# A change to a kernel

A Trainium2 kernel in raw Bass. Each change is traced through the code before it is run; then its result is given, and at the end why.

## The inputs

From the reference program:

~~~python
kernel_name = 'mk_flamingo_gated_d2_seqx_r4_1c288c'
~~~

The reference program's inputs, by name, type and shape:

~~~text
x: float32 [2, 512, 256]
ctx_768: float32 [2, 1024, 192]
mask_BxS2_bk0: bool [2, 1024]
g_xattn: float32 [2]
g_ffn: float32 [2]
L0_xattn_ln_x_g: float32 [192]
L0_xattn_ln_x_b: float32 [192]
L0_xattn_ln_l_g: float32 [256]
L0_xattn_ln_l_b: float32 [256]
L0_xattn_qn_g: float32 [64]
L0_xattn_kn_g: float32 [64]
L0_xattn_Wq: float32 [256, 256]
L0_xattn_Wkv: float32 [512, 192]
L0_xattn_Wlkv: float32 [512, 256]
L0_xattn_Wo: float32 [256, 256]
L0_xattn_bo: float32 [256]
L0_ffn_k0: bool [512, 1024]
L0_ffn_k1: bool [1024, 1024]
L0_ffn_k2: bool [1024, 256]
L0_ffn_s0: float32 []
L0_ffn_s1: float32 []
L0_ffn_s2: float32 []
L1_xattn_Wq: float32 [256, 1024]
L1_xattn_Wk: float32 [192, 1024]
L1_xattn_Wv: float32 [192, 1024]
L1_xattn_Wo: float32 [1024, 256]
L1_xattn_bo: float32 [256]
L1_ffn_gate_w: float32 [16, 256]
L1_ffn_gate_bias: float32 [16]
L1_ffn_w1: float32 [16, 192, 256]
L1_ffn_w2: float32 [16, 256, 192]
L1_ffn_w3: float32 [16, 192, 256]
L1_ffn_ws1: float32 [192, 256]
L1_ffn_ws2: float32 [256, 192]
L1_ffn_ws3: float32 [192, 256]
~~~

## The kernel

This version passes the check below. Parts that the changes do not touch are left out, as marked.

~~~python
from contextlib import ExitStack
import concourse.bass as bass
from concourse import mybir
from concourse.alu_op_type import AluOpType as ALU
F32 = mybir.dt.float32
F32R = mybir.dt.float32r
U8 = mybir.dt.uint8
U32 = mybir.dt.uint32
ACT = mybir.ActivationFunctionType
AX = mybir.AxisListType
P = 128
NB, S, D = 2, 512, 256
KT = D // P
TT = S // P
NCTX, DC = 1024, 192
DC1 = DC - P
CT = NCTX // P
DH = 64
NK0 = NCTX + S
NK1 = NCTX
HG = 4
NG1 = 1024 // DH // HG
UNITS = 16
BLOCKS = UNITS // 2
FF = 1024
MT = FF // P
E, EI = 16, 192
ET = 26
LN_EPS = 1e-5
SCALE = DH ** -0.5
BIG = 3.0e38
PROJ_BANKS = [0, 1, 3, 4, 0, 1, 3, 4, 2, 5, 3, 4, 2, 5]
AHEAD_F3, AHEAD_Y, AHEAD_G = 2, 4, 4
FIRST_ORDER = [2, 3, 4, 5, 6, 7, 8, 9, 10, 11, 12, 13, 0, 1]
FIRST_BANKS = [0, 1, 2, 3, 0, 1, 2, 3, 0, 1, 2, 3, 2, 3]
CTX_BANKS = [3, 4, 2, 5]
LN_BANKS = [(0, 1), (6, 7)]
# ... lines 38 to 41 left out
WE_COLS = 768
CHUNK = 1024
R_LN, R_W, R_XC = 0, 4096, 10240
R_AT = 2048
R_ATT0 = 14336
R_ATT1 = 18432
R_COLS = 40960
CONST = ["ln_x_g0", "ln_x_g1", "ln_x_b0", "ln_x_b1", "ln_l_g0", "ln_l_g1", "ln_l_b0", "ln_l_b1",
         "qn", "kn", "s0", "s1", "s2", "gx0", "gx1", "gf0", "gf1"]
NC_ = len(CONST)
def build(nc, x_d, ctx_d, ctxT_d, mask_d, cst_d, bo_d, gbias_d, w0_d, k0_d, k1_d, k2_d, w1_d, gw_d, we_d,
          eye_d, ones_d, iota_d, out_d, comb_d):
    with ExitStack() as stack:
        program(nc, stack, x_d, ctx_d, ctxT_d, mask_d, cst_d, bo_d, gbias_d, w0_d, k0_d, k1_d, k2_d, w1_d,
                gw_d, we_d, eye_d, ones_d, iota_d, out_d, comb_d)
def program(nc, stack, x_d, ctx_d, ctxT_d, mask_d, cst_d, bo_d, gbias_d, w0_d, k0_d, k1_d, k2_d, w1_d,
            gw_d, we_d, eye_d, ones_d, iota_d, out_d, comb_d):
    def sb(name, shape, dt=F32):
        return stack.enter_context(nc.sbuf_tensor(name, shape, dt))
    def sem(name):
        return stack.enter_context(nc.semaphore(name))
    R = sb("R", [P, R_COLS], F32R)
# ... lines 64 to 75 left out
    FA = sb("FA", [P, 4096])
    FB = sb("FB", [P, 2816])
# ... lines 78 to 80 left out
    LNH0 = R[:, R_LN:R_LN + 1024].rearrange("p (k n) -> p k n", k=KT)
    LNL0 = R[:, R_LN + 1024:R_LN + 2048].rearrange("p (k n) -> p k n", k=KT)
    LNH = R[:, R_LN:R_LN + 2048].rearrange("p (k n) -> p k n", k=KT)
    LNL = R[:, R_LN + 2048:R_LN + 4096].rearrange("p (k n) -> p k n", k=KT)
    XC0 = [R[:, R_XC + 2048 * j:R_XC + 2048 * (j + 1)].rearrange("p (k n) -> p k n", k=2) for j in range(2)]
    XC1 = [R[:, R_XC + 4096 * j:R_XC + 4096 * (j + 1)].rearrange("p (k n) -> p k n", k=2) for j in range(2)]
    zero = R[:, 9728:9728 + P]
    WH = R[:, R_W:R_W + W0_COLS]
    WL = R[:, R_W + W0_COLS:R_W + 2 * W0_COLS]
    xn = [FA[:, 1536 + D * t:1536 + D * (t + 1)] for t in range(TT)]
    late0 = [FA[:, 2048 + D * t:2048 + D * (t + 1)] for t in range(TT)]
    late1 = [FA[:, 2048:2304], FA[:, 2304:2560], FA[:, 3584:3840], FA[:, 3840:4096]]
    early = [wst[:, 1536:1792], wst[:, 1792:2048], xs[:, 0:256], xs[:, 256:512]]
    ctx_v = [buf[:, 0:CT * DC].rearrange("p (t n) -> p t n", t=CT) for buf in (FA, wst)]
    ctx_aff = [[FB[:, 1792 + 512 * kt:2304 + 512 * kt] for kt in range(2)],
               [FA[:, 1024 + 512 * kt:1536 + 512 * kt] for kt in range(2)]]
    PS = stack.enter_context(nc.psum_tensor("PS", [P, 8, 512], F32))
    class Attention:
        def __init__(self, layer):
            self.layer = layer
            nk = NK0 if layer == 0 else NK1
            self.nk, self.kt, self.ng, self.nb = nk, nk // P, nk // 512, nk // 512
            at = R_ATT0 if layer == 0 else R_ATT1
            def take(cols):
                nonlocal at
                at += cols
                return R[:, at - cols:at]
            self.q = take(HG * 512).rearrange("p (j n) -> p j n", j=HG)
            self.k = take(HG * nk).rearrange("p (j n) -> p j n", j=HG)
            self.q_lo = (take(1024) if layer == 1 else R[:, R_AT:R_AT + 1024]).rearrange("p (j n) -> p j n", j=2)
            self.v = take(self.kt * 512).rearrange("p (t h c) -> p t h c", h=HG, c=P)
            self.pt = [take(2 * self.kt * 256).rearrange("p (r t n) -> p r t n", r=2, t=self.kt) for _ in range(2)]
            if layer == 1:
                self.at = [[take(1024).rearrange("p (j n) -> p j n", j=2) for _ in range(2)]] * NB
            else:
                self.at = [[R[:, at_b + 1024 * j:at_b + 1024 * (j + 1)].rearrange("p (j n) -> p j n", j=2)
                            for j in range(2)] for at_b in (R_AT, R_XC)]
            self.probs = FA[:, 0:2 * nk].rearrange("p (r n) -> p r n", r=2)
            self.tmp = FA[:, 3072:3584].rearrange("p (r n) -> p r n", r=2)
            self.wo = (W0 if layer == 0 else W1)["wo"]
            self.score = [PS[:, 3 * r:3 * r + self.nb, :].rearrange("p b n -> p (b n)") for r in range(2)]
        def turn(self, u, g_):
            if g_ == 0:
                return PS[:, 6, :]
            return PS[:, 2, :] if self.layer == 1 else PS[:, 3 * (u % 2) + g_, :]
    L0, L1 = Attention(0), Attention(1)
    halves = [(slice(0, DH), slice(DH, P)), (slice(DH, P), slice(0, DH))]
    def key_block(i):
        return (i, slice(0, 512)) if i < 2 else ((i - 2) // 3, slice((i - 2) % 3 * 512, (i - 2) % 3 * 512 + 512))
    def key_low(eng, i, h):
        (rows, other), (p, cols) = halves[h], key_block(i)
        lo = L0.q_lo[rows, p, cols] if i < 2 else L0.k[other, 2 * p + h, cols]
        hi = (L0.q if i < 2 else L0.k)[rows, 2 * p + h, cols]
        return eng.tensor_tensor(lo, FA[rows, 512 * i:512 * i + 512], hi.bitcast(F32), ALU.subtract)
# ... lines 135 to 154 left out
    RT = FB[:, 2048:2816]
# ... lines 156 to 166 left out
    s = {n: sem(n) for n in names}
    def first(eng, name, value):
        if not isinstance(value, int) or value > 0:
            eng.wait_ge(s[name], value)
    class Steps:
        def __init__(self, eng, name):
            self.eng, self.sem, self.base, self.n = eng, s[name], 0, 0
        def __call__(self, ins):
            self.n += 1
            ins.then_inc(self.sem, 1)
        def wait(self):
            self.eng.wait_ge(self.sem, self.base + self.n)
    mm = nc.tensor.matmul
    eye_ap = eye[:, :]
    def three(pairs):
        out = []
        for (ah, al), (bh, bl) in pairs:
            out += [(ah, bh), (al, bh), (ah, bl)]
        return out
    def group(out, passes, skip=False):
        for n, (a, b) in enumerate(passes):
            last = mm(out, a, b, start=(n == 0), stop=(n == len(passes) - 1), skip_group_check=skip)
        return last
    def wcol(layer, name, kt, width, a, b):
        off = (W0 if layer == 0 else W1)[name] + kt * width
        return off + a, off + b
    def wpair(layer, name, kt, width, a, b, rows=P):
        lo, hi = wcol(layer, name, kt, width, a, b)
        return WH[0:rows, lo:hi], WL[0:rows, lo:hi]
    def context_passes(layer, name, width, a, b, xc, c, z, weights_first):
        w0, w1 = wpair(layer, name, 0, width, a, b), wpair(layer, name, 1, width, a, b)
        x0 = tuple(xc[j][:, 0, c:z] for j in range(2))
        pairs = [(w0[0], x0[0]), (w0[1], x0[0]), (w0[0], x0[1]),
                 (w1[0], xc[0][:, 1, c:z]), (w1[0][0:DC1], xc[1][0:DC1, 1, c:z])]
        return pairs if weights_first else [(x_, w) for w, x_ in pairs]
    block = stack.enter_context(nc.Block())
    @block.sync
    def _(sp):
# ... lines 205 to 226 left out
        sp.dma_start(bo[:, :], bo_d[1:2, :].partition_broadcast(P)).then_inc(s["bo_in"], 16)
        sp.wait_ge(s["turned"], 2 * UNITS * L0.ng)
        sp.wait_ge(s["o_sum"], 2 * BLOCKS)
        sp.dma_start(k0b, k0_d.rearrange("(k p) n -> p k n", p=P)).then_inc(s["k0_in"], 16)
        sp.wait_ge(s["ln_turned"], NB + 1)
# ... lines 232 to 234 left out
        def context_load(c):
            kt, h = c // 2, c % 2
            for to in ((0,) if kt == 0 else (0, DC1)):
                rows = P if kt == 0 else DC1
                sp.dma_start(FB[to:to + rows, 1024 * h:1024 * h + 1024],
                             ctxT_d[kt * P:kt * P + rows, h * 1024:h * 1024 + 1024]).then_inc(s[f"ctxT_in{h}"], 16)
        def ffn_load(m):
            sp.dma_start(k12b[:, m % 2, 0:FF], k1_d[m]).then_inc(s[f"k1_in{m % 2}"], 16)
            sp.dma_start(k12b[:, m % 2, FF:FF + D], k2_d[m]).then_inc(s[f"k1_in{m % 2}"], 16)
# ... lines 244 to 270 left out
        def comb_load(row, r, name):
            for half in range(2):
                sp.dma_start(comb[64 * half:64 * half + 64, r, :],
                             comb_d[bass.ds(row + half, 1), :].partition_broadcast(64).rearrange("q o n -> q (o n)")
                             ).then_inc(s[name], 16)
# ... lines 276 to 290 left out
    def _(pool):
        step = Steps(pool, "pool_step")
        g = nc.gpsimd
        def split(hi, lo, src):
            step(g.tensor_scalar(hi, src, 1.0, 0.0, ALU.mult, ALU.add))
            step.wait()
            return g.tensor_tensor(lo, src, hi.bitcast(F32), ALU.subtract)
        def stack_low(c, n):
            return g.tensor_scalar(WH[DC1:P, c:c + n], WL[DC1:P, c:c + n].bitcast(F32), 1.0, 0.0, ALU.mult, ALU.add)
        def copy_queries(L, C, count):
            name = "qk0_hi" if L.layer == 0 else "pj_hi"
            pool.wait_ge(s[name], count)
            for slot in range(HG):
                rows, other = halves[slot % 2]
                pool.sem_inc(s["pool_free"], 1)
                g.tensor_scalar(L.q[other, slot, :], L.q[rows, slot, :].bitcast(F32), 1.0, 0.0, ALU.mult,
                                ALU.add).then_inc(s["q_twice"], 1)
                pool.wait_ge(s["q_twice"], HG * C + slot + 1)
            pool.sem_inc(s["pool_free"], 1)
# ... lines 310 to 320 left out
        for b in range(NB):
# ... lines 322 to 332 left out
            for i in range(8):
                pool.wait_ge(s["qk0_hi"], 8 * b + i + 1)
                key_low(g, i, 1).then_inc(s["qk0_lo_pool"], 1)
                pool.wait_ge(s["qk0_lo_pool"], 8 * b + i + 1)
        pool.wait_ge(s["at_lo"], 4)
        pool.wait_ge(s["wo_done"], 4)
# ... lines 339 to 416 left out
    def _(pe):
        def ln_turn(n, banks, tokens=xn):
            pe.wait_ge(s["ln_xn"], n)
            for kt in range(KT):
                for t in range(TT):
                    last = nc.tensor.transpose(PS[:, banks[kt], t * P:t * P + P], tokens[t][:, kt * P:kt * P + P], eye_ap)
            last.then_inc(s["ln_turned"], 1)
        def scores(L, C, u, n):
            U0 = UNITS * C
            G0 = L.ng * UNITS * C if L.layer == 0 else 32 * C + 32
            p, h, qt = u // 8, (u // 2) % 2, ((u // 4) % 2) * 2 + u % 2
            rows = slice(DH * h, DH * h + DH)
            if n == 0:
                first(pe, "expd", U0 + u - 1)
            elif L.layer == 0 and u >= 2:
                pe.wait_ge(s["p_lo"], G0 + L.ng * (u - 2) + n + 1)
            tok, keys = slice(qt * P, qt * P + P), slice(n * 512, n * 512 + 512)
            last = group(L.score[u % 2][:, keys],
                         [(L.q[:, 2 * p + h, tok], L.k[:, 2 * p + h, keys]),
                          (L.q_lo[rows, p, tok], L.k[rows, 2 * p + h, keys])])
            if n == L.nb - 1:
                last.then_inc(s["scored"], 1)
            elif n == 1:
                last.then_inc(s["scored_context"], 1)
        def attention(L, b, C, filler=None):
            U0, K0 = UNITS * C, BLOCKS * C
            G0 = L.ng * UNITS * C if L.layer == 0 else 32 * C + 32
            def turn(u, g_):
                G = G0 + L.ng * u + g_
                if g_ == 0:
                    pe.wait_ge(s["expd"], U0 + u + 1)
                if L.layer == 1 or g_ == 0:
                    first(pe, "p_lo", G - L.ng + 1)
                out = L.turn(u, g_)
                for i in range(4):
                    c = (4 * g_ + i) * P
                    last = nc.tensor.transpose(out[:, i * P:i * P + P], L.probs[:, u % 2, c:c + P], eye_ap)
                last.then_inc(s["turned"], 1)
            def values(k, half):
                hd = 2 * (k // 4) + k % 2
                if half == 0:
                    pe.wait_ge(s["p_lo"], G0 + L.ng * (2 * k + 2))
                    first(pe, "o_sum", K0 + k)
                n = L.kt // 2
                for kt in range(half * n, half * n + n):
                    for j in range(2):
                        last = mm(PS[:, 7, 0:256], L.v[:, kt, hd, :], L.pt[j][:, k % 2, kt, :],
                                  start=(kt == 0 and j == 0), stop=(kt == L.kt - 1 and j == 1))
                if half == 1:
                    last.then_inc(s["pv_done"], 1)
            if L.layer == 0:
                pe.wait_ge(s["q_twice"], HG * C + HG)
                for u in (0, 1):
                    for n in range(L.nb):
                        scores(L, C, u, n)
            first(pe, "x_att", 2 * C - 1)
            for u in range(UNITS + 2):
                if u < UNITS:
                    for g_ in range(L.ng):
                        turn(u, g_)
                if u + 2 < UNITS:
                    scores(L, C, u + 2, 0)
                    if L.layer == 1:
                        scores(L, C, u + 2, 1)
                elif filler:
                    filler(u)
                if u == 2:
                    first(pe, "x_att", 2 * C)
                if u >= 2:
                    values(u // 2 - 1, u % 2)
                if u + 2 < UNITS and L.layer == 0:
                    scores(L, C, u + 2, 1)
                    scores(L, C, u + 2, 2)
        def out_rows(C):
            pe.wait_ge(s["rspread"], 2 * C + 2)
            for p in range(2):
                for qt in range(TT):
                    c = 512 * p + P * qt
                    last = mm(PS[:, 2 + 3 * p, qt * P:qt * P + P], FA[:, c:c + P], eye_ap, start=True, stop=True)
                last.then_inc(s["rbc"], 1)
        def out_project(L, b, C):
            pe.wait_ge(s["at_lo"], 2 * C + 2)
            for w in range(2):
                for e in range(2):
                    tt = 2 * w + e
                    pairs = [(tuple(L.at[b][j][:, p, tt * P:tt * P + P] for j in range(2)),
                              (WH[:, L.wo + p * D:L.wo + p * D + D], WL[:, L.wo + p * D:L.wo + p * D + D]))
                             for p in range(2)]
                    last = group(PS[:, 6 + w, e * D:e * D + D], three(pairs))
                last.then_inc(s["wo_done"], 1)
        pe.wait_ge(s["cst_in"], 80)
        def context_turn(b, gg):
            pe.wait_ge(s["cx_xn"], b + 1)
            for kt in range(2):
                rows = P if kt == 0 else DC1
                for t in range(4):
                    last = nc.tensor.transpose(PS[0:rows, CTX_BANKS[2 * gg + kt], t * P:t * P + P],
                                               ctx_v[b][:, 4 * gg + t, kt * P:kt * P + rows], eye_ap)
                last.then_inc(s["cx_turned"], 1)
# ... lines 516 to 518 left out
        for b in range(NB):
# ... lines 520 to 523 left out
            def square_sums(i):
                pe.wait_ge(s["qk0_sq"], 8 * b + i + 1)
                for tt in range(TT):
                    last = mm(PS[:, 4, i * 8 + tt * 2:i * 8 + tt * 2 + 2],
                              FB[:, 1792 + 512 * (i % 2) + tt * P:1792 + 512 * (i % 2) + tt * P + P],
                              half_ones[:, :], start=True, stop=True)
                last.then_inc(s["qk0_ss"], 1)
# ... lines 531 to 546 left out
            def value_tile(t):
                if t >= 3:
                    pe.wait_ge(s["v0_lo"], 12 * b + t - 2)
                if t < CT:
                    passes = context_passes(0, "kv", 512, 256, 512, XC0, t * P, t * P + P, False)
                else:
                    c = (t - CT) * P
                    passes = three([((LNH0[:, kt, c:c + P], LNL0[:, kt, c:c + P]), wpair(0, "lkv", kt, 512, 256, 512))
                                    for kt in range(KT)])
                group(PS[:, 5 + t % 3, 0:256], passes).then_inc(s["v0_done"], 1)
            for t in range(3):
                value_tile(t)
            for i in range(8):
                if i >= 4:
                    pe.wait_ge(s["qk0_scaled"], 8 * b + i - 3)
                pe.wait_ge(s["qk0_spread"], 8 * b + i + 1)
                for tt in range(TT):
                    c = 1792 + 512 * (i % 2) + tt * P
                    last = mm(PS[:, i % 4, tt * P:tt * P + P], FB[:, c:c + P], eye_ap, start=True, stop=True)
                last.then_inc(s["qk0_rb"], 1)
                value_tile(3 + i)
            value_tile(11)
            pe.wait_ge(s["qk0_lo"], 8 * b + 8)
            pe.wait_ge(s["qk0_lo_pool"], 8 * b + 8)
            pe.wait_ge(s["v0_lo"], 12 * b + 12)
            attention(L0, b, b)
            pe.wait_ge(s["expd"], UNITS * (b + 1))
            pe.wait_ge(s["p_lo"], L0.ng * UNITS * (b + 1))
            ln_turn(2 * NB + b if b == 0 else 2 * NB + 1, LN_BANKS[0], early)
            if b == 0:
                context_turn(1, 0)
            out_rows(b)
            if b == 0:
                pe.wait_ge(s["at_norm"], 2)
                context_turn(1, 1)
            out_project(L0, b, b)
        pe.wait_ge(s["fw0_ready"], KT)
        for j in range(2 * MT):
            h, m = j // MT, j % MT
            if j == 4:
                pe.wait_ge(s["x_att"], 4)
                ln_turn(2 * NB + 2, LN_BANKS[1])
            if m == 0:
                pe.wait_ge(s["ln_lo"], 2 * NB + 2 * (h + 1))
            if j >= 4:
                pe.wait_ge(s["f_act"], j - 3)
            passes = [(fw0[:, kt, m * P:m * P + P], X[:, kt, h * 512:h * 512 + 512])
                      for kt in range(KT) for X in (LNH, LNL)]
            group(PS[:, j % 4, :], passes).then_inc(s["f1_done"], 1)
        pe.wait_ge(s["zeroed"], 1)
        for w in range(4):
            last = mm(PS[:, 4 + w, :], zero, LNH[:, 0, 0:512], start=True, stop=False, skip_group_check=True)
        pe.wait_ge(s["f_lo"], 2 * MT)
        def ffn2(j, m, r, h):
            if h == 0:
                pe.wait_ge(s["fw1_ready"], m + 1)
            pe.wait_ge(s["f_act"], 2 * MT + j - 3)
            passes = [(fw1[:, r, kt, :], X[:, kt, h * 512:h * 512 + 512]) for kt in range(MT) for X in h1]
            group(PS[:, (2 * r + h) % 4, :], passes).then_inc(s["f2_done"], 1)
        def ffn3(j, r, h):
            pe.wait_ge(s["f_lo"], 2 * MT + j + 1)
            for tt in range(TT):
                T = TT * h + tt
                for part in range(2):
                    last = mm(PS[:, 4 + T // 2, (T % 2) * D:(T % 2) * D + D], fh2[:, h, part, tt * P:tt * P + P],
                              fw2[:, r, :], start=False, stop=False, skip_group_check=True)
            last.then_inc(s["f3_done"], 1)
# ... lines 614 to 640 left out
        def router(b):
            pe.wait_ge(s["ln_lo"], 6 * NB + 2 * (b + 1))
            for t in range(TT * b, TT * b + TT):
                c = t * P
                passes = three([((LNH[:, kt, c:c + P], LNL[:, kt, c:c + P]), (gw[0][:, kt, :], gw[1][:, kt, :]))
                                for kt in range(KT)])
                last = group(PS[:, 3, t * E:t * E + E], passes)
            last.then_inc(s["gate_done"], 1)
        def heads(g_, more):
            for b in range(NB):
                C = 2 * g_ + b + 2
                nxt = b == 0 or more
                J1 = 28 * g_ + 14 * (b + 1)
                def next_projections(u):
                    if u < UNITS - 1 or u > UNITS:
                        return
                    if u == UNITS - 1 and b == 1:
                        pe.wait_ge(s["w1q_split"], g_ + 2)
                    pe.wait_ge(s["expd"], UNITS * C + u)
                    project(1 - b, J1, range(2) if u == UNITS - 1 else range(2, 4))
                attention(L1, b, C, next_projections if nxt else None)
                if nxt:
                    project(1 - b, J1, range(4, 6))
                else:
                    pe.wait_ge(s["expd"], UNITS * C + UNITS)
                    ln_turn(4 * NB + 1, LN_BANKS[0], late0)
                out_rows(C)
# ... lines 668 to 680 left out
        def first_scores(C, J1, u):
            if u == 0:
                pe.wait_ge(s["q_twice"], HG * C + HG)
            pe.wait_ge(s["pj_lo"], J1 + (14 if u else 6))
            for n in range(L1.nb):
                scores(L1, C, u, n)
# ... lines 687 to 703 left out
        def zero_banks(w):
            return mm(PS[:, w, :], zero, LNH[:, 0, 0:512], start=True, stop=False, skip_group_check=True)
        def gate_up(j, tile, r, h):
            if h == 0:
                pe.wait_ge(s["e_split_in"], tile + 1)
            first(pe, "e_full", j - 1)
            for part in (1, 0):
                c = part * 256
                pairs = [((ew[r][0][:, c + kt * P:c + kt * P + P], ew[r][1][:, c + kt * P:c + kt * P + P]),
                          (LNH[:, kt, h * 512:h * 512 + 512], LNL[:, kt, h * 512:h * 512 + 512]))
                         for kt in range(KT)]
                group(PS[:, 2 * h + part, :], three(pairs)).then_inc(s["g_done" if part == 0 else "u_done"], 1)
        def down(j, tile, r, h):
            if h == 0:
                pe.wait_ge(s["e_split_out"], tile + 1)
            pe.wait_ge(s["e_lo"], j + 1)
            for tt in range(TT):
                T = TT * h + tt
                for a, w in three([((eh[:, h, 0, tt * P:tt * P + P], eh[:, h, 1, tt * P:tt * P + P]),
                                    (ew[r][0][:, 512:768], ew[r][1][:, 512:768]))]):
                    last = mm(PS[:, 4 + T // 2, (T % 2) * D:(T % 2) * D + D], a, w,
                              start=False, stop=False, skip_group_check=True)
            last.then_inc(s["e_y"], 1)
# ... lines 727 to 761 left out
    def _(act):
        a_ = nc.scalar.activation
        col = {n: cst[:, i:i + 1] for i, n in enumerate(CONST)}
        def ln_root(n, cols=TT):
            act.wait_ge(s["ln_var"], n)
            a_(rstd[:, 8:8 + cols], rstd[:, 0:cols], ACT.Sqrt).then_inc(s["ln_std"], 1)
        def ln_split(n, b, dst):
            act.wait_ge(s["ln_turned"], n)
            for kt in range(KT):
                a_(dst[:, kt, b * S:b * S + S], PS[:, LN_BANKS[b][kt], :], ACT.Copy).then_inc(s["ln_hi"], 1)
        def exp(L, C, u):
            U0 = UNITS * C
            G0 = L.ng * UNITS * C if L.layer == 0 else 32 * C + 32
            if u == 0:
                first(act, "rsum", C)
                first(act, "rbc", 2 * C)
            act.wait_ge(s["maxed"], U0 + u + 1)
            first(act, "turned", G0 + L.ng * (u - 1))
            a_(L.probs[:, u % 2, :], L.score[u % 2], ACT.Exp, bias=nmax[:, u % 2:u % 2 + 1], scale=1.0,
               accum_out=sums[:, u:u + 1]).then_inc(s["expd"], 1)
        def attention(L, b, C, filler=None):
            U0, K0 = UNITS * C, BLOCKS * C
            G0 = L.ng * UNITS * C if L.layer == 0 else 32 * C + 32
            def out_copy(k):
                h = k % 2
                act.wait_ge(s["pv_done"], K0 + k + 1)
                first(act, "o_sum", K0 + k - 1)
                a_(L.tmp[DH * h:DH * h + DH, k % 2, :], PS[0:DH, 7, 0:256], ACT.Copy).then_inc(s["o_tmp"], 1)
            if L.layer == 0:
                exp(L, C, 0)
            for u in range(UNITS + 3):
                if u >= 4 and u % 2 == 0:
                    out_copy(u // 2 - 2)
                if u < UNITS:
                    for g_ in range(L.ng):
                        G = G0 + L.ng * u + g_
                        act.wait_ge(s["turned"], G + 1)
                        if g_ == 0:
                            first(act, "pv_done", K0 + u // 2 - 1)
                        a_(L.pt[0][:, (u // 2) % 2, 4 * g_:4 * g_ + 4, (u % 2) * P:(u % 2) * P + P],
                           L.turn(u, g_).rearrange("p (t n) -> p t n", t=4), ACT.Copy).then_inc(s["p_hi"], 1)
                if u + 1 < UNITS:
                    exp(L, C, u + 1)
                if filler:
                    filler(u)
        def out_hi(L, b, C):
            for p in range(2):
                act.wait_ge(s["at_norm"], 2 * C + p + 1)
                a_(L.at[b][0][:, p, :], at32[:, p, :], ACT.Copy).then_inc(s["at_hi"], 1)
        act.wait_ge(s["cst_in"], 80)
        a_(tg[:, 0:4], cst[:, CONST.index("gx0"):CONST.index("gx0") + 4], ACT.Tanh).then_inc(s["gates"], 1)
        def context_root(b):
            act.wait_ge(s["cx_var"], b + 1)
            a_(rr[:, CT:2 * CT], rr[:, 0:CT], ACT.Sqrt).then_inc(s["cx_std"], 1)
        def latents(b):
            act.wait_ge(s["ln_turned"], b + 1)
            first(act, "o_sum", BLOCKS * b)
            for kt in range(KT):
                gain = dict(bias=col[f"ln_l_b{kt}"], scale=col[f"ln_l_g{kt}"])
                a_(FA[:, 2560 + 512 * kt:3072 + 512 * kt], PS[:, kt, :], ACT.Identity, **gain).then_inc(s["ln_aff"], 1)
                a_(LNH0[:, kt, :], PS[:, kt, :], ACT.Identity, **gain).then_inc(s["ln_hi"], 1)
        def context(b, i):
            gg, kt = i // 2, i % 2
            rows = P if kt == 0 else DC1
            act.wait_ge(s["cx_turned"], 4 * b + i + 1)
            first(act, "cx_lo", 4 * b + i - 1)
            src = PS[0:rows, CTX_BANKS[i], :]
            gain = dict(bias=col[f"ln_x_b{kt}"][0:rows], scale=col[f"ln_x_g{kt}"][0:rows])
            a_(ctx_aff[b][kt][0:rows, :], src, ACT.Identity, **gain).then_inc(s["cx_aff"], 1)
            a_(XC0[0][0:rows, kt, gg * 512:gg * 512 + 512], src, ACT.Identity, **gain).then_inc(s["cx_hi"], 1)
        ln_root(1)
        context_root(0)
        ln_root(2)
        latents(0)
        for i in range(4):
            context(0, i)
        for b in range(NB):
            for i in range(8):
                act.wait_ge(s["qk0_done"], 8 * b + i + 1)
                a_(FA[:, 512 * i:512 * i + 512], PS[:, i % 4, :], ACT.Copy).then_inc(s["qk0_raw"], 1)
                first(act, "qk0_ss", 8 * b + i - 1)
                a_(FB[:, 1792 + 512 * (i % 2):2304 + 512 * (i % 2)], PS[:, i % 4, :], ACT.Square).then_inc(s["qk0_sq"], 1)
                if i == 1 and b == 0:
                    ln_root(3)
                    context_root(1)
                elif i == 5 and b == 0:
                    ln_root(4)
                elif i == 1:
                    ln_root(2 * NB + 1)
            act.wait_ge(s["qk0_ss"], 8 * b + 8)
            a_(rr[:, 64:128], PS[:, 4, 0:64], ACT.Sqrt).then_inc(s["qk0_norm"], 1)
            def value_hi(t):
                act.wait_ge(s["v0_done"], 12 * b + t + 1)
                a_(L0.v[:, t, :, 0:DH], PS[:, 5 + t % 3, 0:256].rearrange("p (h c) -> p h c", h=HG),
                   ACT.Copy).then_inc(s["v0_hi"], 1)
            for t in range(3):
                value_hi(t)
            for i in range(8):
                value_hi(3 + i)
                act.wait_ge(s["qk0_scaled"], 8 * b + i + 1)
                p, cols = key_block(i)
                for h, (rows, other) in enumerate(halves):
                    last = a_((L0.q if i < 2 else L0.k)[rows, 2 * p + h, cols], FA[rows, 512 * i:512 * i + 512], ACT.Copy)
                last.then_inc(s["qk0_hi"], 1)
            value_hi(11)
            act.wait_ge(s["qk0_lo"], 8 * b + 8)
            act.wait_ge(s["qk0_lo_pool"], 8 * b + 8)
            attention(L0, b, b)
            if b == 0:
                latents(1)
                context(1, 0)
                context(1, 1)
            else:
                ln_split(NB + 1, 0, LNH)
            out_hi(L0, b, b)
            if b == 0:
                context(1, 2)
                context(1, 3)
        for j in range(2 * MT):
            if j == 2:
                ln_root(2 * NB + 2)
            elif j == 6:
                ln_split(NB + 2, 1, LNH)
            act.wait_ge(s["f1_done"], j + 1)
            if j >= 2:
                act.wait_ge(s["f_lo"], j - 1)
            a_(hf[:, j % 2, :], PS[:, j % 4, :], ACT.Relu, scale=tg[:, 4:5]).then_inc(s["f_act"], 1)
        with act.Fori(0, MT // 2) as i:
            for c in range(4):
                act.wait_ge(s["f2_done"], 4 * i + c + 1)
                act.wait_ge(s["f_lo"], 2 * MT + 4 * i + c - 1)
                a_(hf[:, c % 2, :], PS[:, c, :], ACT.Relu, scale=tg[:, 5:6]).then_inc(s["f_act"], 1)
        def project_hi(J0, jobs, order=range(14), banks=PROJ_BANKS):
            for n in jobs:
# ... lines 896 to 898 left out
                if j < 6:
                    for h, (rows, other) in enumerate(halves):
                        if j < 2:
                            ins = a_(L1.q[rows, 2 * j + h, :], src[rows, :], ACT.Copy, scale=SCALE)
                        else:
                            p, c = (j - 2) // 2, (j - 2) % 2 * 512
# ... lines 905 to 908 left out
        def heads(g_, more):
            for b in range(NB):
                C = 2 * g_ + b + 2
                nxt = b == 0 or more
                J1 = 28 * g_ + 14 * (b + 1)
                def next_projections(u):
                    project_hi(J1, {UNITS: range(2), UNITS + 1: range(2, 4)}.get(u, ()))
                def next_norm(u):
                    if u == 2:
                        ln_root(4 * NB + 1)
# ... lines 919 to 938 left out
        def job(j, c):
            act.wait_ge(s["g_done"], AHEAD_G + j + 1)
            a_(silu[:, c % 2, :], PS[:, 2 * (c % 2), :], ACT.Silu).then_inc(s["e_silu"], 1)
            act.wait_ge(s["e_full"], j + 1)
            act.wait_ge(s["e_y"], AHEAD_Y + j - 1)
            a_(eh[:, c % 2, 0, :], hful[:, c % 2, :], ACT.Copy).then_inc(s["e_hi"], 1)
        ln_root(4 * NB + 2)
        job(0, 0)
        ln_split(3 * NB + 2, 1, LNH)
        act.wait_ge(s["gate_done"], 2)
        a_(wst[:, 1728:1856], PS[:, 3, 0:P], ACT.Sigmoid).then_inc(s["gate_sig"], 1)
        for c in range(1, 4):
            job(c, c)
# ... lines 952 to 955 left out
    def _(dve):
        step = Steps(dve, "dve_step")
        v = nc.vector
        def inc(ins, name):
            ins.then_inc(s[name], 1)
        def statistics(src, tiles, means, var, inv):
            for t in range(tiles):
                last = v.bn_stats(st6[:, t, :], src(t))
            step(last)
            step.wait()
            for t in range(tiles):
                last = v.bn_aggr(means[:, t, :], st6[:, t, :])
            step(last)
            step.wait()
            step(v.tensor_scalar(var, means[:, 0:tiles, 1], LN_EPS, None, ALU.add))
            step.wait()
            return v.reciprocal(inv, var)
        def norm_statistics(src):
            inc(statistics(src, TT, mv, rstd[:, 4:8], rstd[:, 0:TT]), "ln_var")
        def norm_apply(n, src, dst=xn):
            dve.wait_ge(s["ln_std"], n)
            for t in range(TT):
                last = v.tensor_scalar(dst[t], src(t), mv[:, t, 0:1], rstd[:, 8 + t:9 + t], ALU.subtract, ALU.mult)
            inc(last, "ln_xn")
        def norm(n, b, src, dst=xn):
            norm_statistics(src)
            norm_apply(n, src, dst)
        def context_statistics(b):
            dve.wait_ge(s["ctx_in"], 16 * (b + 1))
            inc(statistics(lambda t: ctx_v[b][:, t, :], CT, mvc, rr[:, 2 * CT:3 * CT], rr[:, 0:CT]), "cx_var")
        def context_apply(b):
            dve.wait_ge(s["cx_std"], b + 1)
            for t in range(CT):
                last = v.tensor_scalar(ctx_v[b][:, t, :], ctx_v[b][:, t, :], mvc[:, t, 0:1], rr[:, CT + t:CT + t + 1],
                                       ALU.subtract, ALU.mult)
            inc(last, "cx_xn")
        def x_tiles(b):
            return lambda t: x[:, b * TT + t, :]
        def split_norm(n, b):
            for kt in range(KT):
                dve.wait_ge(s["ln_hi"], 2 * (n - 1) + kt + 1)
                cols = slice(b * S, b * S + S)
                inc(v.tensor_tensor(LNL[:, kt, cols], PS[:, LN_BANKS[b][kt], :], LNH[:, kt, cols].bitcast(F32), ALU.subtract), "ln_lo")
        def maximum(L, C, u):
# ... lines 1000 to 1011 left out
            else:
                dve.wait_ge(s["scored"], U0 + u + 1)
                first(dve, "expd", U0 + u - 1)
                inc(v.tensor_reduce(nmax[:, r:r + 1], L.score[r], AX.X, ALU.max, negate=True), "maxed")
        def attention(L, b, C, filler=None):
            U0, K0 = UNITS * C, BLOCKS * C
            G0 = L.ng * UNITS * C if L.layer == 0 else 32 * C + 32
            def split(u):
                for g_ in range(L.ng):
                    dve.wait_ge(s["p_hi"], G0 + L.ng * u + g_ + 1)
                    hi, lo = (L.pt[j][:, (u // 2) % 2, 4 * g_:4 * g_ + 4, (u % 2) * P:(u % 2) * P + P] for j in range(2))
                    turned = L.turn(u, g_).rearrange("p (t n) -> p t n", t=4)
                    inc(v.tensor_tensor(lo, turned, hi.bitcast(F32), ALU.subtract), "p_lo")
            def out_sum(k):
                p, qh, h = k // 4, (k // 2) % 2, k % 2
                dve.wait_ge(s["o_tmp"], K0 + k + 1)
                if k == 0:
                    first(dve, "at_hi", 2 * C)
                rows = slice(DH * h, DH * h + DH)
                inc(v.tensor_tensor(at32[rows, p, qh * 256:qh * 256 + 256], PS[DH:P, 7, 0:256], L.tmp[rows, k % 2, :],
                                    ALU.add), "o_sum")
            def spread_sums():
                dve.wait_ge(s["expd"], U0 + UNITS)
                inc(v.reciprocal(rr[:, 0:UNITS], sums[:, 0:UNITS]), "rsum")
                dve.wait_ge(s["rsum"], C + 1)
                dve.wait_ge(s["turned"], G0 + L.ng * UNITS)
                for p in range(2):
                    for qh in range(2):
                        src = rr[:, 8 * p + 4 * qh:8 * p + 4 * qh + 4].rearrange("p (h q) -> p q h", h=2)
                        dst = FA[:, 512 * p + 256 * qh:512 * p + 256 * qh + 256].rearrange("p (q h c) -> p q h c", q=2, h=2)
                        last = v.tensor_copy(dst, src.unsqueeze(3).to_broadcast([P, 2, 2, DH]))
                    inc(last, "rspread")
            if L.layer == 0:
                maximum(L, C, 0)
            for u in range(UNITS + 3):
                if u + 1 < UNITS:
                    maximum(L, C, u + 1)
                if u >= 4 and u % 2 == 0:
                    out_sum(u // 2 - 2)
                if u < UNITS:
                    split(u)
                if u == UNITS:
                    spread_sums()
                if filler:
                    filler(u)
        def out_norm(L, C):
            dve.wait_ge(s["o_sum"], BLOCKS * C + BLOCKS)
            for p in range(2):
                dve.wait_ge(s["rbc"], 2 * C + p + 1)
                inc(v.tensor_tensor(at32[:, p, :], PS[:, 2 + 3 * p, :], at32[:, p, :], ALU.mult), "at_norm")
        def out_lo(L, b, C):
            for p in range(2):
                dve.wait_ge(s["at_hi"], 2 * C + p + 1)
                inc(v.tensor_tensor(L.at[b][1][:, p, :], at32[:, p, :], L.at[b][0][:, p, :].bitcast(F32), ALU.subtract), "at_lo")
        def out_add(L, b, C):
            first(dve, "x_att", 2 * C)
            for w in range(2):
                dve.wait_ge(s["wo_done"], 2 * C + w + 1)
                xt = x[:, b * TT + 2 * w:b * TT + 2 * w + 2, :].rearrange("p t n -> p (t n)")
                inc(v.scalar_tensor_tensor(xt, PS[:, 6 + w, :], tg[:, L.layer:L.layer + 1], xt, ALU.mult, ALU.add), "x_att")
        dve.wait_ge(s["cst_in"], 80)
        dve.wait_ge(s["gates"], 1)
        s0 = CONST.index("s0")
        step(v.tensor_scalar(tg[:, 4:5], cst[:, s0:s0 + 1], 4.0, None, ALU.mult))
        step(v.tensor_scalar(tg[:, 5:6], cst[:, s0 + 1:s0 + 2], 2.0, None, ALU.mult))
        step(v.tensor_tensor(tg[:, 6:7], cst[:, s0 + 2:s0 + 3], tg[:, 2:3], ALU.mult))
        q_ = CONST.index("qn")
        step(v.tensor_scalar(tg[:, 7:8], cst[:, q_:q_ + 1], SCALE, None, ALU.mult))
        def latents_lo(b):
            for kt in range(KT):
                dve.wait_ge(s["ln_hi"], 2 * b + kt + 1)
                inc(v.tensor_tensor(LNL0[:, kt, :], FA[:, 2560 + 512 * kt:3072 + 512 * kt],
                                    LNH0[:, kt, :].bitcast(F32), ALU.subtract), "ln_lo")
        def context_lo(b, i):
            gg, kt = i // 2, i % 2
            rows = P if kt == 0 else DC1
            cols = slice(gg * 512, gg * 512 + 512)
            dve.wait_ge(s["cx_hi"], 4 * b + i + 1)
            inc(v.tensor_tensor(XC0[1][0:rows, kt, cols], ctx_aff[b][kt][0:rows, :],
                                XC0[0][0:rows, kt, cols].bitcast(F32), ALU.subtract), "cx_lo")
        def mask_bias(b):
            dve.wait_ge(s["mask_in"], 16 * (b + 1))
            inc(v.tensor_scalar(maskbias, mask8, BIG, -BIG, ALU.mult, ALU.add), "maskbias_ready")
        dve.wait_ge(s["x_in0"], 16)
# ... lines 1096 to 1103 left out
        mask_bias(0)
        latents_lo(0)
        for i in range(4):
            context_lo(0, i)
        for b in range(NB):
            if b == 0:
# ... lines 1110 to 1126 left out
            dve.wait_ge(s["qk0_rr"], b + 1)
            def value_lo(t):
                dve.wait_ge(s["v0_hi"], 12 * b + t + 1)
                inc(v.tensor_tensor(L0.v[:, t, :, DH:P], PS[:, 5 + t % 3, 0:256].rearrange("p (h c) -> p h c", h=HG),
                                    L0.v[:, t, :, 0:DH].bitcast(F32), ALU.subtract), "v0_lo")
            def spread(i):
                if i >= 2:
                    dve.wait_ge(s["qk0_rb"], 8 * b + i - 1)
                c = 1792 + 512 * (i % 2)
                inc(v.tensor_copy(FB[:, c:c + 512].rearrange("p (n c) -> p n c", c=DH),
                                  rr[:, 8 * i:8 * i + 8].unsqueeze(2).to_broadcast([P, 8, DH])), "qk0_spread")
            spread(0)
            for t in range(3):
                value_lo(t)
            for i in range(8 + 1):
                if i + 1 < 8:
                    spread(i + 1)
                if i < 8:
                    dve.wait_ge(s["qk0_rb"], 8 * b + i + 1)
                    gain = tg[:, 7:8] if i < 2 else cst[:, q_ + 1:q_ + 2]
                    raw = FA[:, 512 * i:512 * i + 512]
                    inc(v.scalar_tensor_tensor(raw, raw, gain, PS[:, i % 4, :], ALU.mult, ALU.mult), "qk0_scaled")
                if i >= 1:
                    dve.wait_ge(s["qk0_hi"], 8 * b + i)
                    inc(key_low(v, i - 1, 0), "qk0_lo")
                value_lo(3 + i)
            dve.wait_ge(s["bo_added"], b + 1)
            attention(L0, b, b)
            if b == 0:
                latents_lo(1)
                context_lo(1, 0)
                context_lo(1, 1)
            else:
                split_norm(NB + 1, 0)
            out_norm(L0, b)
            out_lo(L0, b, b)
            if b == 0:
                context_lo(1, 2)
                context_lo(1, 3)
                mask_bias(1)
            else:
                dve.wait_ge(s["k0_in"], 16)
                for kt in range(KT):
                    inc(v.tensor_tensor(fw0[:, kt, :], k0b[:, kt, :], k0b[:, KT + kt, :], ALU.subtract), "fw0_ready")
            out_add(L0, b, b)
        dve.wait_ge(s["x_att"], 4)
        norm(2 * NB + 2, 1, x_tiles(1))
        def ffn_split(j, r, hi, lo):
            dve.wait_ge(s["f_act"], j + 1)
            inc(v.tensor_copy(hi, hf[:, r, :]), "f_hi")
            dve.wait_ge(s["f_hi"], j + 1)
            inc(v.tensor_tensor(lo, hf[:, r, :], hi.bitcast(F32), ALU.subtract), "f_lo")
        for j in range(2 * MT):
            h, m = j // MT, j % MT
            if j == 6:
                split_norm(NB + 2, 1)
            ffn_split(j, j % 2, h1[0][:, m, h * 512:h * 512 + 512], h1[1][:, m, h * 512:h * 512 + 512])
        with dve.Fori(0, MT // 2) as i:
# ... lines 1185 to 1187 left out
        def x_update(gate, name, banks=range(4)):
            for w in banks:
                xt = x[:, 2 * w:2 * w + 2, :].rearrange("p t n -> p (t n)")
                last = v.scalar_tensor_tensor(xt, PS[:, 4 + w, :], tg[:, gate:gate + 1], xt, ALU.mult, ALU.add)
                if name == "out_ready":
                    last.then_inc(s[name], 2)
            return last
# ... lines 1195 to 1212 left out
        def heads(g_, more):
            for b in range(NB):
                C = 2 * g_ + b + 2
                nxt = b == 0 or more
                J1 = 28 * g_ + 14 * (b + 1)
                def next_projections(u):
                    project_lo(J1, {UNITS: range(2), UNITS + 1: range(2, 4)}.get(u, ()))
                def next_norm(u):
                    if u == 1:
                        dve.wait_ge(s["x_att"], 2 * C)
                        norm_statistics(x_tiles(0))
                    elif u == 4:
                        norm_apply(4 * NB + 1, x_tiles(0), late0)
# ... lines 1226 to 1241 left out
        def ffn_out(b):
            dve.wait_ge(s["f3_done"], AHEAD_F3 + 2 * MT - 1 + b)
            inc(x_update(6, "x_ffn", range(2 * b, 2 * b + 2)), "x_ffn")
# ... lines 1245 to 1261 left out
        def job(j, c, comb_seen):
            r, h = c // 2, c % 2
            dve.wait_ge(s["u_done"], j + 1)
            if comb_seen is not None:
                dve.wait_ge(s[f"comb_in{r}"], comb_seen)
            inc(v.tensor_tensor(hcomb[:, h, :], PS[:, 2 * h + 1, :], comb[:, r, h * 512:h * 512 + 512], ALU.mult), "e_comb")
            dve.wait_ge(s["e_comb"], j + 1)
            dve.wait_ge(s["e_silu"], j + 1)
            inc(v.tensor_tensor(hful[:, h, :], hcomb[:, h, :], silu[:, h, :], ALU.mult), "e_full")
        def job_low(j, c):
            h = c % 2
            dve.wait_ge(s["e_hi"], j + 1)
            inc(v.tensor_tensor(eh[:, h, 1, :], hful[:, h, :], eh[:, h, 0, :].bitcast(F32), ALU.subtract), "e_lo")
# ... lines 1275 to 1281 left out
        NT = NB * TT
# ... lines 1283 to 1287 left out
        def do(ins):
            step(ins)
            step.wait()
# ... lines 1291 to 1358 left out
def kernel(**inputs):
# ... lines 1360 to 1363 left out
    def pack(*parts):
        out = []
        for w in parts:
            rows, cols = w.shape
            tiles = -(-rows // 128)
            full = np.zeros((tiles * 128, cols), w.dtype)
            full[:rows] = w
            if rows == DC:
                full[rows:] = w[128:]
            out.append(full.reshape(tiles, 128, cols).transpose(1, 0, 2).reshape(128, tiles * cols))
        return np.concatenate(out, axis=1)
# ... lines 1375 to 1377 left out
    def experts(routed, shared):
        pad = np.zeros((-len(shared) % 128, D), shared.dtype)
        return np.concatenate([shared, pad, routed.reshape(E * EI, D)]).T
# ... lines 1381 to 1386 left out
    def column(v):
        full = np.zeros(128, np.float32)
        full[:len(v)] = v
        return full
    def same(v):
        return np.broadcast_to(v, 128)
    cst = np.stack([column(a["L0_xattn_ln_x_g"][:128]), column(a["L0_xattn_ln_x_g"][128:]),
# ... lines 1394 to 1396 left out
                    np.tile(a["L0_xattn_qn_g"], 2), np.tile(a["L0_xattn_kn_g"], 2),
# ... lines 1398 to 1411 left out
    args = [nc.dram_tensor(k, v.shape, mybir.dt.from_np(v.dtype), kind="ExternalInput").ap() for k, v in arrays.items()]
    out = nc.dram_tensor("out", (NB, S, D), F32, kind="ExternalOutput").ap()
    comb = nc.dram_tensor("comb", (3 * E, NB * S), F32, kind="Internal").ap()
# ... lines 1415 to 1418 left out
~~~

## The check

Each version is built for the chip and then run in the instruction-level simulator with its race detector on. The run must end, and the outputs must be finite and agree with the reference within bounds. A version can fail by a data race, a semaphore race, a deadlock, NaN or inf, wrong values, a read of memory that it has not written, or a refusal by the build. The simulator fills memory that was never written with NaN and refuses most reads of bytes that still belong to an earlier tile.

## Change 1, to the kernel above

~~~diff
--- before.py
+++ after.py
@@ -91,9 +91,10 @@
     late0 = [FA[:, 2048 + D * t:2048 + D * (t + 1)] for t in range(TT)]
     late1 = [FA[:, 2048:2304], FA[:, 2304:2560], FA[:, 3584:3840], FA[:, 3840:4096]]
     early = [wst[:, 1536:1792], wst[:, 1792:2048], xs[:, 0:256], xs[:, 256:512]]
+    latent_aff = [[FA[:, 2560:3072], FA[:, 3072:3584]], [FA[:, 3584:4096], FA[:, 1024:1536]]]
     ctx_v = [buf[:, 0:CT * DC].rearrange("p (t n) -> p t n", t=CT) for buf in (FA, wst)]
     ctx_aff = [[FB[:, 1792 + 512 * kt:2304 + 512 * kt] for kt in range(2)],
-               [FA[:, 1024 + 512 * kt:1536 + 512 * kt] for kt in range(2)]]
+               [FA[:, 1536 + 512 * kt:2048 + 512 * kt] for kt in range(2)]]
     PS = stack.enter_context(nc.psum_tensor("PS", [P, 8, 512], F32))
     class Attention:
         def __init__(self, layer):
@@ -466,6 +467,8 @@
                     last.then_inc(s["pv_done"], 1)
             if L.layer == 0:
                 pe.wait_ge(s["q_twice"], HG * C + HG)
+                pe.wait_ge(s["qk0_lo"], 8 * b + 5)
+                pe.wait_ge(s["qk0_lo_pool"], 8 * b + 5)
                 for u in (0, 1):
                     for n in range(L.nb):
                         scores(L, C, u, n)
@@ -474,6 +477,9 @@
                 if u < UNITS:
                     for g_ in range(L.ng):
                         turn(u, g_)
+                if L.layer == 0 and u + 2 == UNITS // 2:
+                    pe.wait_ge(s["qk0_lo"], 8 * b + 8)
+                    pe.wait_ge(s["qk0_lo_pool"], 8 * b + 8)
                 if u + 2 < UNITS:
                     scores(L, C, u + 2, 0)
                     if L.layer == 1:
@@ -482,6 +488,8 @@
                     filler(u)
                 if u == 2:
                     first(pe, "x_att", 2 * C)
+                    if L.layer == 0:
+                        pe.wait_ge(s["v0_lo"], 12 * b + 12)
                 if u >= 2:
                     values(u // 2 - 1, u % 2)
                 if u + 2 < UNITS and L.layer == 0:
@@ -566,13 +574,12 @@
                 last.then_inc(s["qk0_rb"], 1)
                 value_tile(3 + i)
             value_tile(11)
-            pe.wait_ge(s["qk0_lo"], 8 * b + 8)
-            pe.wait_ge(s["qk0_lo_pool"], 8 * b + 8)
-            pe.wait_ge(s["v0_lo"], 12 * b + 12)
-            attention(L0, b, b)
-            pe.wait_ge(s["expd"], UNITS * (b + 1))
+            def next_norm(u):
+                if u == UNITS:
+                    pe.wait_ge(s["p_lo"], L0.ng * (UNITS * b + UNITS - 1))
+                    ln_turn(2 * NB + b, LN_BANKS[0], early)
+            attention(L0, b, b, next_norm)
             pe.wait_ge(s["p_lo"], L0.ng * UNITS * (b + 1))
-            ln_turn(2 * NB + b if b == 0 else 2 * NB + 1, LN_BANKS[0], early)
             if b == 0:
                 context_turn(1, 0)
             out_rows(b)
@@ -815,10 +822,9 @@
             a_(rr[:, CT:2 * CT], rr[:, 0:CT], ACT.Sqrt).then_inc(s["cx_std"], 1)
         def latents(b):
             act.wait_ge(s["ln_turned"], b + 1)
-            first(act, "o_sum", BLOCKS * b)
             for kt in range(KT):
                 gain = dict(bias=col[f"ln_l_b{kt}"], scale=col[f"ln_l_g{kt}"])
-                a_(FA[:, 2560 + 512 * kt:3072 + 512 * kt], PS[:, kt, :], ACT.Identity, **gain).then_inc(s["ln_aff"], 1)
+                a_(latent_aff[b][kt], PS[:, kt, :], ACT.Identity, **gain).then_inc(s["ln_aff"], 1)
                 a_(LNH0[:, kt, :], PS[:, kt, :], ACT.Identity, **gain).then_inc(s["ln_hi"], 1)
         def context(b, i):
             gg, kt = i // 2, i % 2
@@ -866,17 +872,17 @@
             value_hi(11)
             act.wait_ge(s["qk0_lo"], 8 * b + 8)
             act.wait_ge(s["qk0_lo_pool"], 8 * b + 8)
-            attention(L0, b, b)
-            if b == 0:
-                latents(1)
-                context(1, 0)
-                context(1, 1)
-            else:
-                ln_split(NB + 1, 0, LNH)
+            def next_norm(u):
+                if u == UNITS + 1:
+                    if b == 0:
+                        latents(1)
+                    else:
+                        ln_split(NB + 1, 0, LNH)
+            attention(L0, b, b, next_norm)
             out_hi(L0, b, b)
             if b == 0:
-                context(1, 2)
-                context(1, 3)
+                for i in range(4):
+                    context(1, i)
         for j in range(2 * MT):
             if j == 2:
                 ln_root(2 * NB + 2)
@@ -1080,7 +1086,7 @@
         def latents_lo(b):
             for kt in range(KT):
                 dve.wait_ge(s["ln_hi"], 2 * b + kt + 1)
-                inc(v.tensor_tensor(LNL0[:, kt, :], FA[:, 2560 + 512 * kt:3072 + 512 * kt],
+                inc(v.tensor_tensor(LNL0[:, kt, :], latent_aff[b][kt],
                                     LNH0[:, kt, :].bitcast(F32), ALU.subtract), "ln_lo")
         def context_lo(b, i):
             gg, kt = i // 2, i % 2
@@ -1151,18 +1157,18 @@
                     inc(key_low(v, i - 1, 0), "qk0_lo")
                 value_lo(3 + i)
             dve.wait_ge(s["bo_added"], b + 1)
-            attention(L0, b, b)
-            if b == 0:
-                latents_lo(1)
-                context_lo(1, 0)
-                context_lo(1, 1)
-            else:
-                split_norm(NB + 1, 0)
+            def next_norm(u):
+                if u == UNITS + 1:
+                    if b == 0:
+                        latents_lo(1)
+                    else:
+                        split_norm(NB + 1, 0)
+            attention(L0, b, b, next_norm)
             out_norm(L0, b)
             out_lo(L0, b, b)
             if b == 0:
-                context_lo(1, 2)
-                context_lo(1, 3)
+                for i in range(4):
+                    context_lo(1, i)
                 mask_bias(1)
             else:
                 dve.wait_ge(s["k0_in"], 16)
~~~

### Trace

1. Hunks in order.
- Views: `latent_aff` is new. b=0 keeps FA 2560:3584; b=1 gets FA 3584:4096 and 1024:1536. `ctx_aff[1]` moves from FA 1024:2048 to 1536:2560.
- PE `attention`, L0: before the first scores it now waits `qk0_lo` and `qk0_lo_pool` at 8b+5.
- PE loop: the 8b+8 waits move to u == 6.
- PE loop: the `v0_lo` 12b+12 wait moves to u == 2, before `values`.
- PE b loop: three waits before `attention` are removed, `ln_turn` becomes a filler at u == 16, and the later `expd` wait is removed.
- ACT `latents`: the `o_sum` wait is removed and the destination is `latent_aff`.
- ACT b loop: latents or `ln_split` run as a filler at u == 17; four contexts follow `out_hi`.
- DVE: `latents_lo` reads `latent_aff`; a filler runs at u == 17; four `context_lo` follow `out_lo`.

2. FA views. L0 `probs` is FA 0:3072 and `tmp` is 3072:3584. For b=1, `latents(1)` writes 3584:4096, outside both, so dropping the `o_sum` wait exposes no `tmp` read. Its other half, 1024:1536, lies in probs slot 0, whose last reader is PE's `turn(14, 2)`. `latents` waits `ln_turned` 2, raised by PE after those transposes, and matmuls complete in program order. `spread_sums` writes only FA 0:1024. The earlier raw data there (i=2 and i=7) is read by `key_low`; ACT still waits both low semaphores at 8b+8 before its attention. Closed.

3. `ctx_aff[1]` at 1536:2560 lies in probs slots 0 and 1. ACT reaches `context(1, 0)` after `out_hi`, hence after `at_norm`, `rbc`, `rspread` and all of `turned`. Reuse between the two groups is held by `first(act, "cx_lo", 4 * b + i - 1)`: for i=2 it needs 5, which is `context_lo(1, 0)`. Closed.

4. `ln_turn` at u=16 writes banks 0 and 1. Unit 14 used score banks 0-2 and turn banks 6, 1, 2. `p_lo` at 48b+45 means the splits of units 0 to 14 are complete, and `turn(15, 0)` waited `expd` 16b+16. The filler sits in the `elif` branch, reached for u = 14 to 17, so u = 16 occurs. Unit 15 uses banks 3-5 and 6. Closed; the removed `expd` wait is covered by that same turn.

5. Reordering of contexts as a possible cycle, b=0. PE runs `context_turn(1, 0)`, `out_rows`, then waits `at_norm` 2. DVE `out_norm` needs `rbc`; ACT `out_hi` needs `at_norm`; DVE `out_lo` needs `at_hi`; the contexts come after. PE `out_project` needs `at_lo` 2, which depends on no context. No cycle.

6. Operands of the early scores. Units 0 to 7 have p = u // 8 = 0. They read `q` and `q_lo` (i=0,1) and `k` slots 0 and 1 (i=2,3,4), so a count of 5 covers the low parts. Unit 8 is the first with p=1; its scores are issued at u=6, after the 8b+8 waits. The SBUF operands are covered.

7. PSUM of the early scores. `L.score[r]` is banks 3r to 3r+2, so scores(0, n) write banks 0, 1, 2 and scores(1, n) write 3, 4, 5. Just before, `PS[:, i % 4, ...]` held the norm broadcasts: i=4 in bank 0, i=5 in 1, i=6 in 2, i=7 in 3. Value tiles sit in `5 + t % 3`: t=9 in bank 5, t=10 in 6, t=11 in 7. Have their readers finished when PE starts scoring?

8. DVE by hand, b=0. Iteration 5 issues `spread(6)`, `scaled(5)`, `key_low(v, 4, 0)` and `value_lo(8)`. So `qk0_lo` is 5 and `v0_lo` is 9 at its end. Iteration 6 issues `spread(7)`, then `scaled(6)` with `PS[:, i % 4, :]`, a read of bank 2, then `key_low(5)` and `value_lo(9)`, a read of bank 5. Iteration 7 issues `scaled(7)`, a read of bank 3, then `key_low(6)` and `value_lo(10)`. Iteration 8 issues `key_low(7)` and `value_lo(11)`.

9. PE by hand, b=0, at the loop's end. The broadcast for i=7 waits `qk0_scaled` 4 and `qk0_spread` 8. `value_tile(10)` waits `v0_lo` 8 and `value_tile(11)` waits 9. Then come `q_twice` 4, `qk0_lo` 5 and `qk0_lo_pool` 5. The strongest DVE points reached are `spread(7)` and the end of iteration 5. `scaled(6)` follows `spread(7)`, so none of those counts reports it. The pool count of 5 needs `qk0_hi` 5, hence `scaled` 5 only.

10. Do `scores` add a wait? For C=0, u=0 and u=1 call `first(pe, "expd", U0 + u - 1)` with -1 and 0, which emit nothing. So PE issues scores(0, 2) into bank 2 with `scaled(6)` possibly still to read it, scores(1, 0) into bank 3 before `scaled(7)`, and scores(1, 2) into bank 5 before `value_hi(9)` and `value_lo(9)`. The removed `qk0_lo` 8 and `v0_lo` 12 waits ordered exactly these.

11. Could `q_twice` hide the order? `copy_queries` waits `qk0_hi` at a `count` whose call is left out. The copies need only the two query blocks (i=0,1). A count of 8 would imply `scaled(7)` and, by DVE order, `value_lo(9)`; then the banks would be safe. The call comes before Pool's own `key_low` loop, whose per-block `qk0_hi` waits would be pointless after a count of 8. So the printed code points to an early count, though that line is unseen.

12. The later value tiles are safe: `turn(0, 0)` writes bank 6 after `expd` 1, which needs ACT past `value_hi(11)` and DVE past its value loop. `values` on bank 7 wait `v0_lo` 12.

13. Weighing. Moves of FA views, LN banks and contexts hold. The early scores do not: bank 2, 3 and 5 writes by TensorE are unordered with VectorE and ScalarE reads. The Trainium skill's PSUM page says the hardware does not arbitrate such a bank collision, so software must guard the bank. Wrong values could follow on some schedules, but the unordered access comes first, in batch 0. The forecast is a data race over PSUM, with the unseen `count` as the main doubt.

Verdict before the run: it fails with a data race (chance of passing: 10 in 100).

### Result

The version failed with a data race.

~~~text
PsumBankConflict: PSUM bank conflict (core 0): PE WRITE(PS) and the earlier DVE READ(PS) both use PSUM bank 2, partitions 0-31, and nothing orders them: the earlier instruction is DVE instruction #151 and engine PE is only synchronized with DVE instructions through #150.
Prior Instruction I-7640 : DVE TensorScalarPtr wait:S[qk0_rb]>=7 out=[dt.float32@FA_set+3072:[[4096, 128], [1, 512]]] in=[dt.float32@FA_set+3072:[[4096, 128], [1, 512]], dt.float32@cst_set+9:[[52, 128], [1, 1]], dt.float32@PS_set+1024:[[4096, 128], [1, 512]]] op0=AluOpType.mult reverse0=False op1=AluOpType.mult reverse1=False apply_transpose=False is_tensor_scalar_addr=False is_scalar_tensor_tensor=True is_tensor_tensor_scan=False negate_second_output=False  update:S[qk0_scaled]++1
Current Instruction I-854 :  PE Matmult out=[dt.float32@PS_set+1024:[[4096, 128], [1, 512]]] in=[dt.float32r@R_set+17408:[[40960, 128], [1, 512]], dt.float32r@R_set+14336:[[40960, 128], [1, 128]]] start_tensor_calc=True stop_tensor_calc=False tile_size=(128, 128) tile_position=(0, 0) 
~~~

## Trying a fix

Steps 8 to 10 found it. DVE #151, `scaled(6)`, waits `qk0_rb` 7 and reads PSUM bank 2; PE matmul I-854, scores(0, 2), is ordered only through #150. A repair must supply `qk0_scaled` 8b+7 before unit 0, and 8b+8 with `v0_lo` 12b+10 before unit 1.

~~~diff
--- before.py
+++ after.py
@@ -471,4 +471,6 @@
                 pe.wait_ge(s["qk0_lo_pool"], 8 * b + 5)
                 for u in (0, 1):
+                    pe.wait_ge(s["qk0_scaled"], 8 * b + 7 + u)
+                    pe.wait_ge(s["v0_lo"], 12 * b + 9 + u)
                     for n in range(L.nb):
                         scores(L, C, u, n)
~~~

Unit 0 then follows `scaled(4)` to `scaled(6)`, the readers of banks 0 to 2. Unit 1 follows `scaled(7)` on bank 3 and `value_lo(9)`, which itself waits `value_hi(9)`, on bank 5. Bank 4 was read before the spreads. Both counts need only matmuls that PE has already issued, so no cycle appears. What remains is a fault in the moved norms or contexts, or in left-out lines, that this message hid; it weighs little. Chance of passing: 87 in 100.

The patched version passed the check.

The run confirms that the two waits close the race and bring no deadlock; the patched version was not run on a chip. It cures the fault. The cause's "must supply" is too strong for `v0_lo`: `value_tile(11)` has already waited 12b+9, and `value_lo(9)` precedes `scaled(7)`. Given up is overlap of scores(0, 0) and scores(0, 1) with `scaled(6)`; only scores(0, 2) needs 8b+7, so that wait could stand there.

## Why change 1 failed

The deciding rule is in the message and on the Trainium skill's PSUM page. Engines that share a bank and quadrant must be ordered; the chip does not arbitrate, raises an error and may return wrong data. Here the same bytes are also overwritten, so the result on a chip could be wrong (not run). Before the change, `pe.wait_ge(s["qk0_lo"], 8 * b + 8)` ahead of `attention` stood behind every `scaled`.

The trace in hindsight. The forecast was right. Steps 8 to 10 decided it, and they hold.

Step 3 is false in "lies in probs slots 0 and 1": slot 0 is FA 0:1536 and slot 1 is 1536:3072, so FA 1536:2560 lies in slot 1 only. Its conclusion is unaffected. Step 6 is false in "`q` and `q_lo` (i=0,1)": `key_block(1)` gives p = 1, so units 0 to 7 read only the query block i=0; the count of 5 still covers it.

Step 11 rested on a left-out call for `count`; the result settles that `q_twice` gave no order past `spread(7)`. The further pairs in step 10, bank 3 with `scaled(7)` and bank 5 with `value_hi(9)` and `value_lo(9)`, were not reported; the patched version orders both.

To carry over. When a late wait is lowered or moved so that matmuls start sooner, list each PSUM bank they write and check that a remaining wait covers its last reader, besides checking that the SBUF operands are ready.
